# A change to a kernel

A Trainium2 kernel in raw Bass. Each change is traced through the code before it is run; then its result is given, and at the end why.

## The inputs

From the reference program:

~~~python
kernel_name = 'mk_gnn_resnorm_d4_gnn_r16_31a1ea'
~~~

The reference program's inputs, by name, type and shape:

~~~text
x: float32 [3125, 64]
src: int32 [103125]
dst: int32 [103125]
edge_attr_16: float32 [103125, 16]
edge_type_16: int32 [103125]
edge_type_4: int32 [103125]
edge_weight1: float32 [103125, 1]
L0_gnn_We: float32 [16, 64]
L0_gnn_be: float32 [64]
L0_gnn_W1: float32 [64, 64]
L0_gnn_b1: float32 [64]
L0_gnn_W2: float32 [64, 64]
L0_gnn_b2: float32 [64]
L1_gnn_We1: float32 [64, 128]
L1_gnn_as_e1: float32 [8, 16]
L1_gnn_ad_e1: float32 [8, 16]
L1_gnn_b_e1: float32 [128]
L1_gnn_bn1_g: float32 [128]
L1_gnn_bn1_b: float32 [128]
L1_gnn_We2: float32 [128, 256]
L1_gnn_as_e2: float32 [8, 32]
L1_gnn_ad_e2: float32 [8, 32]
L1_gnn_b_e2: float32 [32]
L1_gnn_Wd1: float32 [32, 128]
L1_gnn_as_d1: float32 [8, 16]
L1_gnn_ad_d1: float32 [8, 16]
L1_gnn_b_d1: float32 [128]
L1_gnn_bn2_g: float32 [128]
L1_gnn_bn2_b: float32 [128]
L1_gnn_Wd2: float32 [128, 512]
L1_gnn_as_d2: float32 [8, 64]
L1_gnn_ad_d2: float32 [8, 64]
L1_gnn_b_d2: float32 [64]
L2_gnn_W: float32 [4, 64, 64]
L2_gnn_b: float32 [4, 64]
L2_gnn_w_ih: float32 [192, 64]
L2_gnn_w_hh: float32 [192, 64]
L2_gnn_b_ih: float32 [192]
L2_gnn_b_hh: float32 [192]
L3_gnn_weight: float32 [16, 64, 64]
~~~

## The kernel

This version passes the check below. Parts that the changes do not touch are left out, as marked.

~~~python
from contextlib import ExitStack
import concourse.bass as bass
from concourse import mybir
ALU = mybir.AluOpType
ACT = mybir.ActivationFunctionType
AX = mybir.AxisListType.X
F32 = mybir.dt.float32
I32 = mybir.dt.int32
BF16 = mybir.dt.bfloat16
N, E, D = 3125, 103125, 64
NB = 25
# ... lines 12 to 17 stand in the diff
SP, SL = 116, 896
K = 13
NG = NT // K
BIG = 1.0e30
CHP = [(c, min(512, NP - c)) for c in range(0, NP, 512)]
CHUNKS = [(0, 4), (4, 4), (8, 4), (12, 1)]
NC_ = len(CHUNKS)
SW = 128 * NS
KG = 16
GR = [(c, min(KG, NT - c)) for c in range(0, NT, KG)]
# ... lines 28 to 30 left out
    def __init__(self, sem, step=1):
        self.sem, self.step, self.sent, self.taken = sem, step, 0, 0
    def one(self):
        self.sent += self.step
        return self.sem, self.step
    def now(self):
        return self.sem, self.sent
# ... lines 38 to 40 left out
def build(nc, I, out):
    with ExitStack() as ctx:
# ... lines 43 to 46 left out
        def sig(name):
            return Sig(ctx.enter_context(nc.semaphore(name)))
        def dsig(name):
            return Sig(ctx.enter_context(nc.semaphore(name)), 16)
        def dram(name, shape, dt=F32):
            return nc.dram_tensor(name, shape, dt).ap()
        ps = [ctx.enter_context(nc.psum_tensor(f"ps{i}", [128, 512], F32)) for i in range(8)]
        V, A, T = sig("dve_done"), sig("act_done"), sig("pe_done")
        t2v, t2a, a2v = sig("pe_for_dve"), sig("pe_for_act"), sig("act_for_dve")
        const = sig("pool_consts")
        ident = sb("ident", [128, 128])
        iota = sb("iota", [128, 128])
        ones = sb("ones", [1, 128])
        srcT = sb("srcT_s", [128, NT], I32)
        dstT = sb("dstT_s", [128, NT], I32)
        rel = sb("rel", [128, NT])
# ... lines 63 to 67 left out
        xT = pool[:, 0:NP]
        wl = pool[:, NP:NP + 1600]
        arena = pool[:, NP + 1600:NP + 1600 + 18716]
# ... lines 71 to 76 left out
        idx16 = acc4[:, 1, 1536:1536 + NT].bitcast(I32)
        ew = acc4[:, 1, 1536 + NT:1536 + 2 * NT]
# ... lines 79 to 81 left out
        endT = sb("endT", [128, NT])
        small = sb("small", [128, 240])
        onec = sb("onec", [128, 1])
        cfl = sb("cfl", [SP, 2])
        aux = sb("aux", [128, 2 * SP])
        frow = aux[0:8, :].rearrange("p (a q) -> p a q", a=2)
# ... lines 88 to 93 stand in the diff
        dstS = arena[0:SP, 0:SL + 2].bitcast(I32)
        srcS = arena[0:SP, 4000:4000 + SL].bitcast(I32)
        brow = arena[0:1, 2000:2000 + NT]
        cb = arena[0:SP, 3000:3016]
        ws = arena[0:SP, 8000:8000 + SL]
# ... lines 99 to 106 stand in the diff
        cmul = arena[:, 10816:10816 + NT]
        cval = arena[:, 18306:18306 + 403].bitcast(BF16)
# ... lines 109 to 117 stand in the diff
        filled, flag0, flagged, counted = dsig("cnt_filled"), dsig("flag_zeroed"), dsig("flagged"), dsig("counted")
        counted_ready = sig("counts_ready")
        lists, srcs_in, next_in = dsig("lists_in"), dsig("srcS_in"), dsig("next_in")
        srcT_in = dsig("srcT_in")
        seg_d = dram("seg_d", (NGR, 128, 129))
        slot_d = dram("slot_d", (1, 4352))
        zeroed = dsig("edge_d_zeroed")
# ... lines 125 to 135 left out
        HALVES = ((0, 403), (403, NT))
        def vector_scan(dst, src, back, init):
            v.wait_ge(*V.now())
            if back:
                v.tensor_tensor_scan(out=rv(dst), data0=rv(ne[:, :]), data1=rv(src), initial=init,
                                     op0=ALU.mult, op1=ALU.add).then_inc(*V.one())
            else:
                v.tensor_tensor_scan(out=dst, data0=ns[:, :], data1=src, initial=init,
                                     op0=ALU.mult, op1=ALU.add).then_inc(*V.one())
        def vector_carry(ends, back):
# ... lines 146 to 151 left out
            v.tensor_copy(er, ps[5][0:1, 0:SP]).then_inc(*V.one())
            v.memset(cr[:, SP - 1:SP] if back else cr[:, 0:1], 0.0).then_inc(*V.one())
            v.wait_ge(*V.now())
            if back:
                v.tensor_tensor_scan(out=rv(cr[:, 0:SP - 1]), data0=rv(frow[0:1, 1, 1:SP]), data1=rv(er[:, 1:SP]),
                                     initial=0.0, op0=ALU.mult, op1=ALU.add).then_inc(*V.one())
            else:
                v.tensor_tensor_scan(out=cr[:, 1:SP], data0=frow[0:1, 0, 0:SP - 1], data1=er[:, 0:SP - 1],
                                     initial=0.0, op0=ALU.mult, op1=ALU.add).then_inc(*V.one())
            mark["carried", back] = V.now()
            v.wait_ge(*t2v.next())
            v.tensor_copy(res, ps[6][0:SP, 0:1]).then_inc(*V.one())
            return res
        def vector_prep():
            v.memset(ones[:, :], 1.0).then_inc(*V.one())
            v.memset(onec[:, :], 1.0).then_inc(*V.one())
            v.memset(ACC[:, 0:8 * SL], 0.0).then_inc(*V.one())
            v.memset(ACC[:, 8 * SL:8 * SL + 8 * NTP], -BIG).then_inc(*V.one())
# ... lines 170 to 174 left out
            v.tensor_scalar(dst0[:, :], dst0[:, :], 0.0, float(N), ALU.max, ALU.min).then_inc(*V.one())
            v.tensor_tensor(out=ns[:, :], in0=dstS[:, 1:SL + 1], in1=dstS[:, 0:SL], op=ALU.is_equal).then_inc(*V.one())
            v.tensor_tensor(out=ne[:, :], in0=dstS[:, 1:SL + 1], in1=dstS[:, 2:SL + 2], op=ALU.is_equal).then_inc(*V.one())
            v.tensor_scalar(dstT[:, :], dstT[:, :], 0.0, float(N), ALU.max, ALU.min).then_inc(*V.one())
            v.wait_ge(*V.now())
            v.tensor_copy(brow, dstT[0:1, :]).then_inc(*V.one())
            mark["brow"] = V.now()
            v.wait_ge(*t2v.next())
            for i, (lo, hi) in enumerate(HALVES):
                v.tensor_tensor(out=rel[:, lo:hi], in0=dstT[:, lo:hi], in1=ps[i][:, 0:hi - lo],
                                op=ALU.subtract).then_inc(*V.one())
# ... lines 186 to 188 left out
            for k in range(2):
                v.tensor_copy(cb[:, 8 * k:8 * k + 8], cfl[:, k:k + 1].to_broadcast([SP, 8])).then_inc(*V.one())
            mark["cb"] = V.now()
            v.wait_ge(*t2v.next())
            v.tensor_copy(frow[:, 0:2, :].rearrange("h a p -> h (a p)"), ps[2][0:8, 0:2 * SP]).then_inc(*V.one())
            v.wait_ge(srcs_in.sem, 16)
            v.tensor_tensor(out=sf, in0=srcS, in1=dstS[:, 1:SL + 1], op=ALU.is_equal).then_inc(*V.one())
# ... lines 196 to 198 left out
            v.tensor_tensor(out=sb_, in0=sa_, in1=ne[:, :], op=ALU.mult).then_inc(*V.one())
            v.wait_ge(*V.now())
            v.tensor_tensor(out=sa_, in0=sa_, in1=sb_, op=ALU.subtract).then_inc(*V.one())
            vector_scan(sb_, sa_, True, 0.0)
            vector_scan(sb_, sa_, True, vector_carry(sb_[:, 0:1], True))
# ... lines 204 to 208 left out
            v.tensor_tensor(out=ws, in0=sb_, in1=sf, op=ALU.mult).then_inc(*V.one())
# ... lines 210 to 212 left out
            for c0, m in ((0, 4), (4, 3)):
                v.wait_ge(*t2v.next())
                v.tensor_copy(wv[:, c0:c0 + m, :],
                              ps[c0 // 4][:, 0:SP * m].rearrange("p (c q) -> p c q", q=SP)).then_inc(*V.one())
            v.wait_ge(next_in.sem, 16)
            v.tensor_tensor(out=endT[:, :], in0=dstT[:, :], in1=endT[:, :].bitcast(I32),
                            op=ALU.not_equal).then_inc(*V.one())
            v.tensor_copy(acc[0:D, 0:NP], xT[0:D, :]).then_inc(*V.one())
# ... lines 221 to 240 stand in the diff
            v.scalar_tensor_tensor(out=cidx, in0=et4, scalar=25.0, in1=cidx, op0=ALU.mult,
                                   op1=ALU.add).then_inc(*V.one())
            v.tensor_scalar(ctmp, srcT[:, :], 127, 7, ALU.bitwise_and, ALU.logical_shift_left).then_inc(*V.one())
            v.wait_ge(*V.now())
# ... lines 245 to 250 stand in the diff
            v.tensor_scalar(ctil, ctil, 7, 21, ALU.logical_shift_right, ALU.logical_shift_left).then_inc(*V.one())
            v.wait_ge(*V.now())
            v.tensor_tensor(out=cidx, in0=cidx, in1=ctmp, op=ALU.bitwise_or).then_inc(*V.one())
            v.wait_ge(*V.now())
            v.tensor_tensor(out=cidx, in0=cidx, in1=ctil, op=ALU.bitwise_or).then_inc(*V.one())
            v.memset(zero, 0.0).then_inc(*V.one())
            mark["cidx"] = V.now()
        def sync_keys():
            s.dma_start(et4, I["et4T"][:, :]).then_inc(*types_in.one())
            s.dma_start(et4S, I["et4S"][:, :]).then_inc(*types_in.one())
            s.wait_ge(*mark["keys"])
# ... lines 262 to 277 stand in the diff
        dseg = [ACC[:, 3 * ACW + 520 * j:3 * ACW + 520 * (j + 1)].rearrange("p (g c) -> p g c", c=130).bitcast(I32)
                for j in range(2)]
        fseg = [ACC[:, 3 * ACW + 1040 + 516 * j:3 * ACW + 1040 + 516 * (j + 1)].rearrange("p (g c) -> p g c", c=129)
                for j in range(2)]
        dseg_in, fseg_out = [dsig("dseg0_in"), dsig("dseg1_in")], [dsig("fseg0_out"), dsig("fseg1_out")]
        def vector_segments(j):
# ... lines 284 to 288 left out
            v.tensor_tensor(out=flags, in0=dseg[b][:, 0:n, 1:129], in1=dseg[b][:, 0:n, 0:128],
                            op=ALU.is_equal).then_inc(*V.one())
            v.wait_ge(*V.now())
            v.tensor_scalar(flags, flags, -1.0, BIG, ALU.add, ALU.mult).then_inc(*V.one())
            mark["seg", j] = V.now()
        def sync_segments(j):
            if j < NSG:
# ... lines 296 to 298 left out
                s.dma_start(dseg[j % 2][:, 0:n, :],
                            I["dstR"][SG * j:SG * j + n].rearrange("g p c -> p g c")).then_inc(*dseg_in[j % 2].one())
# ... lines 301 to 306 left out
        def sync_multiplicity(gi):
# ... lines 308 to 311 left out
                s.wait_ge(*mark["cidx"])
            if gi % 2 == 0:
                if p >= 2:
# ... lines 315 to 322 stand in the diff
            for i, (lo, hi) in enumerate(HALVES):
                mm = t.matmul(ps[i][:, 0:hi - lo], ones[0:1, 0:128], brow[:, lo:hi], start=True, stop=True)
            mm.then_inc(*t2v.one())
            t.wait_ge(*mark["cb"])
            for k in range(2):
                mm = t.transpose(ps[2][0:8, SP * k:SP * (k + 1)], cb[:, 8 * k:8 * k + 8], ident[0:SP, 0:SP])
            mm.then_inc(*t2v.one())
            cmp_, cr = small[0:SP, 236:237], small[0:1, SP:2 * SP]
            for back in (False, True):
                t.wait_ge(*mark["ends", back])
                t.transpose(ps[5][0:1, 0:SP], cmp_, ident[0:SP, 0:SP]).then_inc(*t2v.one())
                t.wait_ge(*mark["carried", back])
                t.transpose(ps[6][0:SP, 0:1], cr, ident[0:1, 0:1]).then_inc(*t2v.one())
            t.wait_ge(*mark["ws"])
            for c0, m in ((0, 4), (4, 3)):
                for c in range(c0, c0 + m):
                    mm = t.transpose(ps[c0 // 4][:, SP * (c - c0):SP * (c - c0) + SP],
                                     ws[:, 128 * c:128 * c + 128], ident[0:SP, 0:SP])
                mm.then_inc(*t2v.one())
        def gpsimd_prep():
            g.memset(ident[:, :], 0.0).then_inc(*const.one())
# ... lines 344 to 346 left out
            g.affine_select(out=ident[:, :], in_=ident[:, :], compare_op=ALU.not_equal, fill=1.0,
                            base=0, pattern=[[-1, 128]], channel_multiplier=1).then_inc(*const.one())
            g.iota(ctil, [[1, NT]], base=0, channel_multiplier=0).then_inc(*const.one())
            g.iota(node[:, :], [[128, NB]], base=0, channel_multiplier=1).then_inc(*const.one())
        def sync_prep():
            s.dma_start(srcT[:, :], I["srcT"][:, :]).then_inc(*srcT_in.one())
            s.dma_start(dstT[:, :], I["dstT"][:, :]).then_inc(*lists.one())
            s.dma_start(cst[:, :], I["cst"][:, :]).then_inc(*lists.one())
            s.dma_start(dst0[:, :], I["dst0"][:, :]).then_inc(*lists.one())
            s.dma_start(dstS, I["dstS"][:, :]).then_inc(*lists.one())
            s.dma_start(xn[:, :, :], I["x"].rearrange("(b p) f -> p b f", p=128)).then_inc(*lists.one())
            s.dma_start(xT[0:D, :], I["xT"][:, :]).then_inc(*lists.one())
            s.dma_start(srcS, I["srcS"][:, :]).then_inc(*srcs_in.one())
            s.dma_start(endT[:, :].bitcast(I32), I["dstN"][:, :]).then_inc(*next_in.one())
            s.wait_ge(*mark["zeros"])
            s.dma_start(edge_d.rearrange("(p j) h -> p (j h)", p=128),
                        ACC[:, 8 * SL:8 * SL + NTP * 8]).then_inc(*zeroed.one())
# ... lines 364 to 369 left out
        def vector_windows(gi):
            s0 = gi * K // 4 * 4
# ... lines 372 to 401 left out
        def vector_onehot(gi, oh, o, count):
# ... lines 403 to 405 left out
            v.tensor_tensor(out=oh[b], in0=count.unsqueeze(1).to_broadcast([128, K, 128]),
                            in1=rel[:, gi * K:(gi + 1) * K].unsqueeze(2).to_broadcast([128, K, 128]),
                            op=ALU.is_equal).then_inc(*o["oh"].one())
# ... lines 409 to 429 left out
        def vector_layernorm():
# ... lines 431 to 437 left out
            v.tensor_scalar(mu, mu, 1.0 / D, None, ALU.mult).then_inc(*V.one())
            v.wait_ge(*V.now())
            v.tensor_tensor(out=xn[:, :, :], in0=xn[:, :, :], in1=br(mu), op=ALU.subtract).then_inc(*V.one())
            v.wait_ge(*V.now())
            v.tensor_tensor(out=sq, in0=xn[:, :, :], in1=xn[:, :, :], op=ALU.mult).then_inc(*V.one())
# ... lines 443 to 445 left out
            v.tensor_scalar(var, var, 1.0 / D, 1e-5, ALU.mult, ALU.add).then_inc(*V.one())
# ... lines 447 to 450 left out
            v.tensor_tensor(out=xn[:, :, :], in0=xn[:, :, :], in1=br(rs), op=ALU.mult).then_inc(*V.one())
# ... lines 452 to 504 left out
        def vector_l0():
# ... lines 506 to 511 left out
            v.tensor_copy(count0, iota[:, :]).then_inc(*V.one())
            v.memset(unit0, 1.0).then_inc(*V.one())
# ... lines 514 to 518 left out
            for gi in range(NG):
# ... lines 520 to 522 left out
                v.wait_ge(arrived_l0[q].sem, 16 * K * (gi // GB0 + 1))
# ... lines 524 to 557 left out
        def sync_w0():
            s.dma_start(We[0:16, :], I["L0_gnn_We"][:, :]).then_inc(*w0.one())
            s.dma_start(We[16:17, :], I["L0_gnn_be"].unsqueeze(0)).then_inc(*w0.one())
            s.dma_start(W1, I["L0_gnn_W1"][:, :]).then_inc(*w0.one())
            s.dma_start(W2, I["L0_gnn_W2"][:, :]).then_inc(*w0.one())
            s.dma_start(b1, I["L0_gnn_b1"].unsqueeze(1)).then_inc(*w0.one())
            s.dma_start(b2, I["L0_gnn_b2"].partition_broadcast(128)).then_inc(*w0.one())
        def sync_l0():
            s.wait_ge(*mark["l0_ready"])
            s.wait_ge(*zeroed.now())
            for gi in range(NG):
# ... lines 569 to 571 left out
                s.dma_start(ea[b], I["eaT"][:, gi * K * 128:(gi + 1) * K * 128]).then_inc(*ea_in[b].one())
# ... lines 573 to 586 left out
        def sync_weights(kin, C, W_in, as_in, ad_in):
            HC = 8 * C
            s.dma_start(wl[0:kin, 0:HC], W_in[:, :]).then_inc(*gat_w.one())
            for o, x in ((512, as_in), (1024, ad_in)):
                s.dma_start(wl[:, o:o + HC], x.rearrange("h c -> (h c)").partition_broadcast(128)).then_inc(*gat_w.one())
        def vector_l0_end():
# ... lines 593 to 596 left out
            v.tensor_tensor(out=cum, in0=cum, in1=deg, op=ALU.subtract).then_inc(*V.one())
# ... lines 598 to 602 left out
            v.tensor_scalar(first2[:, :], start[:, :], 7, None, ALU.logical_shift_right).then_inc(*V.one())
            v.tensor_copy(cval, cmul).then_inc(*counted_ready.one())
# ... lines 605 to 607 left out
            v.tensor_scalar(low[:, :], start[:, :], 127, None, ALU.bitwise_and).then_inc(*V.one())
            v.memset(fpair[:, :, 0:1], 1.0).then_inc(*V.one())
            v.wait_ge(*V.now())
            v.tensor_scalar(fpair[:, :, 1], low[:, :], 0.0, None, ALU.is_equal).then_inc(*V.one())
# ... lines 612 to 626 left out
        def tensor_l0_end():
# ... lines 628 to 637 left out
            for j, b0 in enumerate(range(0, NB, 8)):
                nb = min(8, NB - b0)
                if j >= 2:
                    t.wait_ge(*mark["mlp", j - 2])
                for b in range(b0, b0 + nb):
                    mm = t.matmul(ps[2 + j % 2][:, D * (b - b0):D * (b - b0) + D], xT[0:D, 128 * b:128 * b + 128], W2,
                                  start=True, stop=True)
# ... lines 645 to 651 stand in the diff
        def gpsimd_flags():
            g.wait_ge(*flag0.now())
            g.wait_ge(*mark["fslot"])
            for b in range(NB):
# ... lines 656 to 659 left out
            g.wait_ge(*filled.now())
# ... lines 661 to 667 left out
        sync_weights(64, 16, I[L + "We1"], I[L + "as_e1"], I[L + "ad_e1"])
        barrier()
        packed, eT, mxT = sig("gat_packed"), sig("gat_eT"), sig("gat_maxT")
        logit, prob, wready = sig("gat_logit"), sig("gat_prob"), sig("gat_weighted")
        tile_mm, tile_oh, tile_out = sig("gat_tile_mm"), sig("gat_tile_oh"), sig("gat_tile_out")
        lists_g = [dsig("gat_lists0"), dsig("gat_lists1")]
        gat_d, gat_sc, gat_b = (dsig(f"gat_{x}") for x in ("dd", "sc", "bias"))
        ini_in, ini_out, ini_back = dsig("gat_ini_in"), dsig("gat_ini_out"), dsig("gat_ini_back")
        tab = dsig("gat_table")
        gat_g = [dsig(f"gat_rows{j}") for j in range(3)]
        bn_in = dsig("bn_in")
        flag_in, slot_out = dsig("flag_in"), dsig("slot_out")
        scale_mm, scaled, turned, turn_out = sig("gat_scale_mm"), sig("gat_scaled"), sig("gat_turned"), sig("gat_turn_out")
        slot_hot, slot_mm, slot_add = sig("gat_slot_hot"), sig("gat_slot_mm"), sig("gat_slot_add")
        A5 = ACC[:, :].rearrange("p (i n) -> p i n", i=5)
        CHS = [(c, min(512, SW - c)) for c in range(0, SW, 512)]
        nsum = pool[:, 16300:16300 + ACW]
        frs, grs, nrow = (ACC[0:1, SPL * j:SPL * (j + 1)] for j in (2, 3, 4))
        QS, CS = 16, SW // 16
# ... lines 687 to 692 stand in the diff
            s.wait_ge(flagged.sem, 16 * NB)
            s.wait_ge(*zeroed.now())
# ... lines 695 to 701 stand in the diff
            elif gi == 18:
                s.wait_ge(*slot_out.now())
                s.dma_start(relS[:, 0:NS], row_d[0, 0:SW].rearrange("(b p) -> p b", p=128)).then_inc(*rel_in.one())
                firsts = row_d[0, 0:SW].rearrange("(b c) -> b c", c=128)[:, 0]
                s.dma_start(first_s, firsts.partition_broadcast(128)).then_inc(*rel_in.one())
                by_seg = slot_d[0, 0:SW].rearrange("(q c) -> q c", q=QS).unsqueeze(0).to_broadcast([8, QS, CS])
                s.dma_start(neg[:, 0:CS], by_seg).then_inc(*neg_in.one())
                ends = slot_d[0, CS:CS + SW].rearrange("(q c) -> q c", q=QS)[:, 0:1].unsqueeze(0).to_broadcast([8, QS, 1])
                s.dma_start(neg[:, CS:CS + 1], ends).then_inc(*neg_in.one())
        def vector_slot_map(gi):
            if gi == 3:
                v.wait_ge(flag_in.sem, 32)
                v.tensor_tensor_scan(out=nrow, data0=onec[0:1, 0:1].to_broadcast([1, SPL]), data1=frs, initial=-1.0,
                                     op0=ALU.mult, op1=ALU.add).then_inc(*V.one())
            elif gi == 5:
                v.tensor_tensor(out=frs[:, 0:SPL - 1], in0=frs[:, 0:SPL - 1], in1=grs[:, 1:SPL],
                                op=ALU.add).then_inc(*V.one())
            elif gi == 7:
                v.wait_ge(*V.now())
                v.tensor_copy(winS[:, 0:NS], nrow[:, 0:SW].rearrange("o (b c) -> o b c", c=128)[:, :, 0]).then_inc(*V.one())
                v.tensor_scalar(grs, frs, -BIG, None, ALU.mult).then_inc(*V.one())
                mark["slot_first"] = V.now()
# ... lines 724 to 729 stand in the diff
        def gat(name, kin, C, dst, following, bn):
            HC = 8 * C
            RW = HC + 8
# ... lines 733 to 741 left out
            ht = dram(name + "_h", (NP, RW))
            dtb = dram(name + "_d", (NP, 8))
            hb = arena[:, 0:NB * RW].rearrange("p (b f) -> p b f", f=RW)
            pr = arena[0:kin, NB * RW:NB * RW + HC]
            wa = arena[0:kin, NB * RW + HC:NB * RW + HC + 16]
# ... lines 747 to 753 left out
            layer = "abcd".index(name)
# ... lines 755 to 780 left out
            def vector_table():
                v.wait_ge(*weights)
                v.wait_ge(*V.now())
                for k, vec in ((0, av), (1, dv)):
                    v.wait_ge(*V.now())
                    v.tensor_tensor(out=pr, in0=w, in1=vec[0:kin, :], op=ALU.mult).then_inc(*V.one())
# ... lines 787 to 808 left out
                v.tensor_copy(count, iota[:, :]).then_inc(*V.one())
# ... lines 810 to 818 left out
            def tensor_table():
# ... lines 820 to 836 left out
                t.transpose(ps[4][:, 448:504], fw[0:56, :], ident[0:56, 0:56]).then_inc(*t2v.one())
# ... lines 838 to 865 left out
            count, wp = ps[7][:, 0:128], ps[7][:, 128:256]
# ... lines 867 to 879 left out
            def vector_edge_onehot(c, n):
# ... lines 881 to 883 left out
                v.tensor_tensor(out=ohr[:, k:k + n, :], in0=count.unsqueeze(1).to_broadcast([128, n, 128]),
                                in1=rel[:, c:c + n].unsqueeze(2).to_broadcast([128, n, 128]),
                                op=ALU.is_equal).then_inc(*tile_oh.one())
# ... lines 887 to 892 left out
            def vector_edge_logits(gi):
# ... lines 894 to 903 left out
                v.scalar_tensor_tensor(out=e, in0=e, scalar=0.2, in1=e, op0=ALU.mult, op1=ALU.max).then_inc(*V.one())
# ... lines 905 to 911 left out
                v.tensor_tensor(out=e, in0=e, in1=ml[0:r, :], op=ALU.subtract).then_inc(*logit.one())
            def vector_edge_weights(gi):
# ... lines 914 to 917 left out
                v.tensor_tensor(out=wk, in0=pC[:, 0:8 * n].rearrange("p (k h) -> p k h", h=8),
                                in1=wsT[:, c:c + n].unsqueeze(2).to_broadcast([128, n, 8]), op=ALU.mult).then_inc(*V.one())
# ... lines 920 to 924 left out
                for c1, m in halves(gi):
                    j = c1 - c
                    for q in range(j, j + m, PIECE):
                        n_ = min(PIECE, j + m - q)
                        gv = rows[:, q:q + n_, 8:RW].rearrange("p k (h c) -> p k h c", h=8)
                        product = v.tensor_tensor(out=gv, in0=gv,
                                                  in1=wk[:, q:q + n_, :].unsqueeze(3).to_broadcast([128, n_, 8, C]),
                                                  op=ALU.mult)
# ... lines 933 to 940 left out
            def vector_pass():
                vector_edge_prepare(0)
                for gi in range(NGR):
                    vector_edge_weights(gi)
                    if gi + 1 < NGR:
# ... lines 946 to 951 stand in the diff
                a.wait_ge(logit.sem, lg0 + gi + 1)
                a.activation(e, e, ACT.Exp).then_inc(*prob.one())
            def planes(tile):
# ... lines 955 to 960 left out
            def scalar_slots(tile, reg):
                last = tile % S == S - 1 or tile == NT - 1
# ... lines 963 to 989 left out
            def tensor_turn_scores(gi):
# ... lines 991 to 994 left out
                t.transpose(eR[0:8 * n, :], sc[:, b, 0:8 * n], ident[:, :]).then_inc(*eT.one())
            def tensor_turn_back(gi):
# ... lines 997 to 1001 left out
                t.transpose(pC[:, 0:r], et[0:r, b, :], ident[0:r, 0:r]).then_inc(*mxT.one())
            def tensor_tile(tile):
# ... lines 1004 to 1012 left out
                if tile % S == S - 1 or tile == NT - 1:
                    mm.then_inc(*tile_mm.one())
            def tensor_pass():
                tensor_turn_scores(0)
                tensor_turn_back(0)
                for gi in range(NGR):
# ... lines 1019 to 1021 left out
                    for k in range(n):
                        tensor_tile(c + k)
                        if k == TURN and gi + 1 < NGR:
                            tensor_turn_scores(gi + 1)
                        if k == BACK and gi + 1 < NGR:
# ... lines 1027 to 1032 stand in the diff
                        if c >= RT and c % S == 0:
                            g.wait_ge(tile_mm.sem, tm0 + set_of(c - RT))
                        g.indirect_dma_start(
                            out=gbr[:, c % RT, 0:RW], out_offset=None, in_=ht,
                            in_offset=bass.IndirectOffsetOnAxis(ap=srcT[:, c:c + 1], axis=0)).then_inc(*gat_g[gi % 3].one())
                        if layer == 3:
                            scatter_counts(p0 + (p1 - p0) * c // NT, p0 + (p1 - p0) * (c + 1) // NT)
                g.wait_ge(*tile_out.now())
                s0 = p0 if layer < 3 else p1
                scatter_counts(s0, s0 + BESIDE)
            def gpsimd_merge():
                s0 = (p0 if layer < 3 else p1) + BESIDE
                for b in range(NS):
                    g.wait_ge(slot_mm.sem, smm0 + b + 1)
                    scatter_counts(s0 + b, s0 + b + 1)
                if layer == 3:
                    scatter_counts(s0 + NS, NT)
# ... lines 1050 to 1086 left out
            def sync_slots():
# ... lines 1088 to 1091 left out
                if dst is not None:
                    s.dma_start(small[0:C, 0:1], dst[1].unsqueeze(1)).then_inc(*gat_b.one())
                else:
                    for j, x in enumerate(bn):
                        s.dma_start(small[:, j:j + 1], x.unsqueeze(1)).then_inc(*bn_in.one())
# ... lines 1097 to 1100 left out
            def vector_wholes():
                v.memset(nsum[:, :], 0.0).then_inc(*V.one())
                v.tensor_scalar(con, neg, 0.0, None, ALU.is_equal).then_inc(*V.one())
# ... lines 1104 to 1106 left out
                v.tensor_scalar(whole[:, 2:4], whole[:, 0:2], 0.0, None, ALU.is_equal).then_inc(*V.one())
# ... lines 1108 to 1130 left out
            def vector_slots():
# ... lines 1132 to 1141 left out
                v.tensor_tensor(out=xm, in0=xm, in1=fl, op=ALU.subtract).then_inc(*V.one())
                mark["slot_x"] = V.now()
                v.wait_ge(*a2v.next())
                v.tensor_tensor(out=xw, in0=xw, in1=fac, op=ALU.mult).then_inc(*V.one())
# ... lines 1146 to 1149 left out
                v.tensor_tensor(out=fl, in0=fl, in1=xw, op=ALU.subtract).then_inc(*V.one())
# ... lines 1151 to 1155 left out
                v.tensor_tensor(out=xw, in0=fl, in1=fac, op=ALU.mult).then_inc(*V.one())
# ... lines 1157 to 1160 left out
            def tensor_slots():
# ... lines 1162 to 1166 left out
                for k in range(2):
                    t.wait_ge(*mark["ends", k])
                    t.transpose(ps[5][0:1, 0:128], fl[:, CS - 1:CS], ident[:, :])
                    t.transpose(ps[5][0:1, 128:256], fr[:, 0:1], ident[:, :]).then_inc(*ends_mm.one())
                    t.wait_ge(carried.sem, cr0 + k + 1)
                    t.transpose(ps[6][:, 0:1], crow[:, 0, 0:128], ident[0:1, 0:1])
                    t.transpose(ps[6][:, 1:2], crow[:, 1, 1:129], ident[0:1, 0:1]).then_inc(*carry_mm.one())
            def blocks(j):
                return range(4 * j, min(4 * j + 4, NS)) if 0 <= j < len(CHS) else ()
            def vector_merge():
                v.wait_ge(*V.now())
                for j in range(len(CHS) + 1):
                    if j < len(CHS):
                        c, w_ = CHS[j]
                        for i in range(NPL):
                            v.wait_ge(scale_mm.sem, sc_0 + j * NPL + i + 1)
                            x = A5[0:M, NPL - 1 - i, c:c + w_]
                            v.tensor_tensor(out=x, in0=x, in1=ps[(j * NPL + i) % 3][0:M, 0:w_],
                                            op=ALU.mult).then_inc(*scaled.one())
                    for b in blocks(j - 1):
                        if b >= 2:
                            v.wait_ge(slot_mm.sem, smm0 + b - 1)
                        v.tensor_tensor(out=shot[b % 2], in0=iota[:, :], in1=relS[:, b:b + 1].to_broadcast([128, 128]),
                                        op=ALU.is_equal).then_inc(*slot_hot.one())
# ... lines 1191 to 1258 left out
        def batchnorm():
# ... lines 1260 to 1263 left out
            def vector_bn():
# ... lines 1265 to 1272 left out
                v.tensor_scalar(p[:, 3:4], p[:, 3:4], 1.0 / N, None, ALU.mult).then_inc(*V.one())
                v.wait_ge(*V.now())
                v.tensor_scalar(x, x, p[:, 3:4], None, ALU.subtract).then_inc(*V.one())
                v.wait_ge(*V.now())
                v.tensor_tensor(out=o, in0=x, in1=x, op=ALU.mult).then_inc(*V.one())
# ... lines 1278 to 1283 left out
                v.tensor_scalar(p[:, 4:5], p[:, 4:5], 1.0 / N, 1e-5, ALU.mult, ALU.add).then_inc(*V.one())
# ... lines 1285 to 1288 left out
                v.tensor_tensor(out=p[:, 5:6], in0=p[:, 5:6], in1=p[:, 1:2], op=ALU.mult).then_inc(*V.one())
                v.memset(xT[:, N:NP], 0.0).then_inc(*V.one())
# ... lines 1291 to 1306 left out
        gat("d", 128, 64, (xT, I[L + "b_d2"]), None, None)
# ... lines 1308 to 1311 left out
        idx_in, w2 = dsig("idx_in"), dsig("w2_in")
        for dst_, src_ in ((ew, "ewT"), (idx16, "et16T")):
            s.dma_start(dst_, I[src_][:, :]).then_inc(*idx_in.one())
# ... lines 1315 to 1319 left out
        table = arena[:, 0:9600].bitcast(BF16).rearrange("p (b t k f) -> p b t k f", t=4, k=3, f=D)
        rest = [arena[:, 9600 + 256 * j:9856 + 256 * j] for j in range(2)]
        hot = [arena[:, 10112 + 128 * j:10240 + 128 * j] for j in range(2)]
        ysum = [arena[:, 10368 + 64 * j:10432 + 64 * j] for j in range(2)]
        ring = [x.bitcast(BF16).rearrange("p (j c) -> p j c", c=128) for x in (
            arena[:, 10550:13750], arena[:, 13750:16950], *(
# ... lines 1326 to 1332 stand in the diff
            s.dma_start(wc[0:D, :], I["L2_W"][:, :]).then_inc(*w2.one())
            s.dma_start(wc[D:D + 1, :], I["L2_gnn_b"].rearrange("t e -> (t e)").unsqueeze(0)).then_inc(*w2.one())
            s.dma_start(wih, I["L2_wih"][:, :]).then_inc(*w2.one())
            s.dma_start(whh, I["L2_whh"][:, :]).then_inc(*w2.one())
            s.dma_start(bih, I["L2_bih"][:, :]).then_inc(*w2.one())
            s.dma_start(bhh, I["L2_bhh"][:, :]).then_inc(*w2.one())
        def vector_l2_prep():
            v.wait_ge(*idx_in.now())
            v.scalar_tensor_tensor(out=idx16, in0=srcT[:, :], scalar=16.0, in1=idx16, op0=ALU.mult,
# ... lines 1342 to 1349 left out
        tb4 = [dsig(f"table_out{j}") for j in range(4)]
# ... lines 1351 to 1354 left out
        def vector_block(b, width, per, base):
            hb, j = block_buffers(width), b % 4
            for i, c in enumerate(range(0, width, 512)):
                if (b + i) % 2:
                    v.wait_ge(*t2v.next())
                    if b >= 4:
                        v.wait_ge(tb4[j].sem, base[j] + 16 * (b // 4))
# ... lines 1362 to 1364 left out
        def scalar_block(b, width, per, base):
            hb, j = block_buffers(width), b % 4
            for i, c in enumerate(range(0, width, 512)):
                if not (b + i) % 2:
                    a.wait_ge(*t2a.next())
                    if b >= 4:
                        a.wait_ge(tb4[j].sem, base[j] + 16 * (b // 4))
# ... lines 1372 to 1387 left out
        def vector_gate(i):
# ... lines 1389 to 1396 left out
            v.scalar_tensor_tensor(out=r, in0=ph, scalar=bhh[:, 2:3], in1=r, op0=ALU.add, op1=ALU.mult).then_inc(*V.one())
# ... lines 1398 to 1401 left out
            v.tensor_tensor(out=h, in0=h, in1=n, op=ALU.subtract).then_inc(*V.one())
            v.wait_ge(*V.now())
            v.tensor_tensor(out=h, in0=h, in1=z, op=ALU.mult).then_inc(*V.one())
# ... lines 1405 to 1407 left out
        def scalar_gate(i):
            j, c = i % 2, 256 * i
            w = min(256, NP - c)
# ... lines 1411 to 1418 left out
            a.activation(n, r, ACT.Tanh, bias=bih[:, 2:3]).then_inc(*a2v.one())
        def tensor_gate(i, s0):
            j, c = i % 2, 256 * i
# ... lines 1422 to 1428 stand in the diff
                t.matmul(o, wih[:, 64 * q:64 * q + 64], x, start=True, stop=False)
                mm = t.matmul(o, whh[:, 64 * q:64 * q + 64], h, start=False, stop=True)
            mm.then_inc(*gate2a.one())
            t.matmul(pih[0:D, 0:w], wih[:, 128:192], x, start=True, stop=True)
            t.matmul(pih[0:D, 256:256 + w], whh[:, 128:192], h, start=True, stop=True).then_inc(*gate2v.one())
        def table_stage(tb, wts, kin, width, per):
            base = [x.sent for x in tb4]
            for b in range(NB):
                vector_block(b, width, per, base)
            for b in range(NB):
                scalar_block(b, width, per, base)
# ... lines 1440 to 1443 left out
        def vector_step_pass(o, added, oh):
# ... lines 1445 to 1448 left out
            count = ps[7][:, 0:128]
            v.tensor_copy(count, iota[:, :]).then_inc(*V.one())
# ... lines 1451 to 1458 left out
        def scalar_step_pass(o, arrived, gb):
            a.wait_ge(*mark["step_ready"])
            nb = len(gb)
            for gi in range(NG):
                b = gi % nb
                a.wait_ge(arrived[b].sem, 16 * K * (gi // nb + 1))
# ... lines 1465 to 1495 left out
        def vector_row_rest(r0, b):
# ... lines 1497 to 1499 left out
            v.tensor_tensor(out=rest[b % 2].rearrange("p (t f) -> p t f", f=D),
                            in0=ps[b % 4][:, 0:256].rearrange("p (t f) -> p t f", f=D),
                            in1=table[:, b, :, 0, :], op=ALU.subtract).then_inc(*row_rest.one())
# ... lines 1503 to 1506 left out
        def vector_row_low(r0, b):
            v.wait_ge(row_mid.sem, r0 + b + 1)
            v.tensor_tensor(out=table[:, b, :, 2, :], in0=rest[b % 2].rearrange("p (t f) -> p t f", f=D),
                            in1=table[:, b, :, 1, :], op=ALU.subtract).then_inc(*row_low.one())
# ... lines 1511 to 1536 stand in the diff
                        mm = t.matmul(ps[b % 2][:, 0:192], ring[u % NR][:, i, :],
                                      table[:, j % NB, j // NB, :, :].rearrange("p k f -> p (k f)"),
                                      start=(j == 0), stop=(j == 2 * HALF - 1))
                    mm.then_inc(*half_mm.one())
# ... lines 1541 to 1550 stand in the diff
            v.tensor_tensor(out=w, in0=w, in1=ps[2 + b % 2][0:D, 0:128], op=ALU.add).then_inc(*win_add.one())
# ... lines 1552 to 1570 stand in the diff
                if b - 1 in GATE_AT:
                    vector_gate(GATE_AT[b - 1])
        TAIL = (((0, 4), NCOL - 2), ((4, 8), NCOL - 1), ((8, NB), None))
        def vector_tail(last, r0):
# ... lines 1575 to 1583 left out
        def scalar_gates(last, r0):
            for i in GATE_AT.values():
# ... lines 1586 to 1593 left out
        def tensor_tail(last, stp, r0):
            for (b0, b1), i in TAIL:
                if not last:
                    for b in range(b0, b1):
# ... lines 1598 to 1607 stand in the diff
                    vector_row_low(0, b - 1)
                if b < NB:
                    vector_row_rest(0, b)
        def scalar_first_table():
# ... lines 1612 to 1620 left out
        for stp in range(5):
            last, r0 = stp == 4, NB * (stp + 1)
            vector_counts(stp)
            vector_tail(last, r0)
            tensor_counts(stp)
            tensor_tail(last, stp, r0)
# ... lines 1627 to 1635 left out
        s.dma_start(w3, I["L3_W"][:, :]).then_inc(*w3_in.one())
# ... lines 1637 to 1641 left out
        v.tensor_scalar(acc[0:D, 0:NP], acc[0:D, 0:NP], 0.0, None, ALU.max).then_inc(*V.one())
# ... lines 1643 to 1706 left out
~~~

## The check

Each version is built for the chip and then run in the instruction-level simulator with its race detector on. The run must end, and the outputs must be finite and agree with the reference within bounds. A version can fail by a data race, a semaphore race, a deadlock, NaN or inf, wrong values, a read of memory that it has not written, or a refusal by the build. The simulator fills memory that was never written with NaN and refuses most reads of bytes that still belong to an earlier tile.

## Change 1, to the kernel above

~~~diff
--- before.py
+++ after.py
@@ -12,6 +12,7 @@
 NP = NB * 128
 ACW = NP + 128
 NS = 31
+NS2 = 28
 HALF = 50
 NT = 806
 NTP = 812
@@ -88,6 +89,7 @@
         node = sb("node", [128, NB], I32)
         relS = small[:, 208:240]
         winS = aux[0:1, 100:132].bitcast(I32)
+        rel2, pidx, win2 = pool[:, 21830:21830 + NS2], pool[:, 21860:21861], pool[0:1, 21870:21870 + NS2].bitcast(I32)
         first2, low = aux[:, 0:NB].bitcast(I32), aux[:, NB:2 * NB].bitcast(I32)
         fpair = aux[:, 50:100].rearrange("p (b k) -> p b k", k=2)
         ne = arena[0:SP, 9000:9000 + SL]
@@ -99,8 +101,8 @@
         sf, sa_, sb_ = (arena[0:SP, 5000 + SL * j:5000 + SL * (j + 1)] for j in range(3))
         wv = wsT[:, :].rearrange("p (q c) -> p c q", c=7)
         edge_d = dram("edge_d", (128 * NTP, 8))
-        cnt_d = dram("cnt_d", (NS << 21, 1), BF16)
-        cnt4 = cnt_d.rearrange("(b p j c) o -> b p (j c o)", b=NS, p=128, c=128)
+        cnt_d = dram("cnt_d", (NS2 << 21, 1), BF16)
+        cnt4 = cnt_d.rearrange("(b p j c) o -> b p (j c o)", b=NS2, p=128, c=128)
         key_d = dram("key_d", (SP, SL))
         flag_d = dram("flag_d", (4096, 2))
         cidx = arena[:, 17500:17500 + NT].bitcast(I32)
@@ -109,9 +111,11 @@
         keyT = arena[:, 10010:10010 + NT]
         et4 = arena[:, 11622:11622 + NT].bitcast(I32)
         ctmp = arena[:, 12428:12428 + NT].bitcast(I32)
+        dlow = arena[:, 15750:15750 + SL].bitcast(I32)
         ctil = arena[:, 13234:13234 + NT].bitcast(I32)
         et4S = arena[0:SP, 14040:14040 + SL].bitcast(I32)
         krow = [ACC[:, ACW * (1 + j):ACW * (1 + j) + 2 * K * 128] for j in range(2)]
+        same = [arena[:, 11622 + 256 * j:11622 + 256 * (j + 1)] for j in range(7)]
         zero = arena[:, 14950:15750].bitcast(BF16)
         types_in, key_out = dsig("types_in"), dsig("key_out")
         krow_in = [dsig("krow0_in"), dsig("krow1_in")]
@@ -221,20 +225,19 @@
             v.wait_ge(*const.now())
         def vector_keys():
             v.wait_ge(types_in.sem, 32)
-            d3 = dstS[:, 1:SL + 1].rearrange("p (c e) -> p c e", e=128)
-            k3 = sf.rearrange("p (c e) -> p c e", e=128)
-            v.tensor_tensor(out=k3, in0=d3, in1=d3[:, :, 0:1].to_broadcast([SP, 7, 128]),
-                            op=ALU.subtract).then_inc(*V.one())
+            v.tensor_scalar(dlow[0:SP, 0:SL], dstS[:, 1:SL + 1], 511, None, ALU.bitwise_and).then_inc(*V.one())
             v.scalar_tensor_tensor(out=sa_, in0=srcS, scalar=4.0, in1=et4S, op0=ALU.mult,
                                    op1=ALU.add).then_inc(*V.one())
             v.wait_ge(*V.now())
-            v.scalar_tensor_tensor(out=sf, in0=sf, scalar=12800.0, in1=sa_, op0=ALU.mult,
+            v.scalar_tensor_tensor(out=sf, in0=dlow[0:SP, 0:SL], scalar=12800.0, in1=sa_, op0=ALU.mult,
                                    op1=ALU.add).then_inc(*V.one())
             mark["keys"] = V.now()
             v.scalar_tensor_tensor(out=keyT, in0=srcT[:, :], scalar=4.0, in1=et4, op0=ALU.mult,
                                    op1=ALU.add).then_inc(*V.one())
             v.wait_ge(*V.now())
-            v.scalar_tensor_tensor(out=keyT, in0=rel[:, :], scalar=12800.0, in1=keyT, op0=ALU.mult,
+            v.tensor_scalar(dlow[:, 0:NT], dstT[:, :], 511, None, ALU.bitwise_and).then_inc(*V.one())
+            v.wait_ge(*V.now())
+            v.scalar_tensor_tensor(out=keyT, in0=dlow[:, 0:NT], scalar=12800.0, in1=keyT, op0=ALU.mult,
                                    op1=ALU.add).then_inc(*V.one())
             v.tensor_scalar(cidx, srcT[:, :], 7, None, ALU.logical_shift_right).then_inc(*V.one())
             v.wait_ge(*V.now())
@@ -245,6 +248,8 @@
             v.tensor_tensor(out=cidx, in0=cidx, in1=ctmp, op=ALU.bitwise_or).then_inc(*V.one())
             v.wait_ge(*V.now())
             v.tensor_scalar(cidx, cidx, 7, None, ALU.logical_shift_left).then_inc(*V.one())
+            v.tensor_scalar(ctil, ctil, 1, None, ALU.logical_shift_right).then_inc(*V.one())
+            v.wait_ge(*V.now())
             v.tensor_tensor(out=ctil, in0=ctil, in1=dstT[:, :], op=ALU.add).then_inc(*V.one())
             v.wait_ge(*V.now())
             v.tensor_scalar(ctmp, ctil, 127, None, ALU.bitwise_and).then_inc(*V.one())
@@ -262,16 +267,19 @@
             s.dma_start(key_d, sf).then_inc(*key_out.one())
             s.wait_ge(*mark["zeros"])
             s.dma_start(flag_d.rearrange("(p j) o -> p (j o)", p=128), ACC[:, 4096:4160]).then_inc(*flag0.one())
-        count0, unit0 = ps[5][:, 0:128], ps[5][:, 128:256]
+        count0, unit0 = ps[5][:, 0:128], ps[5][:, 128:384]
         def vector_multiplicity(gi):
             p = gi // 2
             if gi % 2 == 0:
                 v.wait_ge(krow_in[p % 2].sem, 16 * (p // 2 + 1))
             for k in range(K):
                 c = gi * K + k
-                row = krow[p % 2][:, 128 * (c - 2 * p * K):128 * (c - 2 * p * K) + 128]
-                count = v.scalar_tensor_tensor(out=row, in0=row, scalar=keyT[:, c:c + 1], in1=unit0, op0=ALU.is_equal,
-                                               op1=ALU.mult, accum_out=cmul[:, c:c + 1])
+                q = c // 2 - p * K
+                if gi and k == 0:
+                    v.wait_ge(*V.now())
+                row = krow[p % 2][:, 256 * q:256 * q + 256]
+                count = v.scalar_tensor_tensor(out=row if c % 2 else same[k // 2], in0=row, scalar=keyT[:, c:c + 1],
+                                               in1=unit0, op0=ALU.is_equal, op1=ALU.mult, accum_out=cmul[:, c:c + 1])
             count.then_inc(*V.one())
             mark["cmul", gi] = V.now()
         SG, NSG = 4, (NGR + 3) // 4
@@ -315,8 +323,9 @@
                     s.wait_ge(*mark["cmul", 2 * p - 3])
                 row = key_d.rearrange("p j -> (p j)")[gi * K * 128:(gi + 2) * K * 128]
                 s.dma_start(krow[p % 2], row.partition_broadcast(128)).then_inc(*krow_in[p % 2].one())
-                s.dma_start(cnt4[gi // 2][:, 0:2 * HALF * 128].rearrange("p (r c) -> p r c", r=8),
-                            zero.unsqueeze(1).to_broadcast([128, 8, 1600])).then_inc(*filled.one())
+                if p < NS2:
+                    s.dma_start(cnt4[p][:, 0:2 * HALF * 128].rearrange("p (r c) -> p r c", r=8),
+                                zero.unsqueeze(1).to_broadcast([128, 8, 1600])).then_inc(*filled.one())
         def tensor_prep():
             t.wait_ge(*const.now())
             t.wait_ge(*mark["brow"])
@@ -645,7 +654,10 @@
                 mm.then_inc(*t2v.one())
         EARLY, BESIDE, MERGED, LATE = 25, 48, NS, 24
         def scatter_counts(c0, c1):
-            for c in range(c0, c1):
+            for i in range(c0, c1):
+                c = 2 * i if i < NT // 2 else 2 * i - NT + 1
+                if i == NT // 2:
+                    g.wait_ge(*counted.now())
                 g.indirect_dma_start(
                     out=cnt_d, out_offset=bass.IndirectOffsetOnAxis(ap=cidx[:, c:c + 1], axis=0),
                     in_=cval[:, c:c + 1], in_offset=None).then_inc(*counted.one())
@@ -687,6 +699,10 @@
         neg = pool[:, 22045:22045 + CS + 1]
         first_s, row_d = pool[:, 13000:13000 + NS], dram("row_d", (1, SPL))
         neg_in, rel_in = dsig("neg_in"), dsig("rel_in")
+        pair_dst, pair_no = pool[:, 13100:13100 + NT].bitcast(I32), pool[:, 13910:13910 + NT // 2].bitcast(I32)
+        pair_s, passed = pool[:, 14320:14320 + NT // 2], pool[:, 14730:14730 + NT // 2]
+        upto, upto0 = pool[:, 15140:15140 + NS2], pool[:, 15170:15170 + NS2]
+        pair_in, pair_nos = dsig("pair_first_in"), sig("pair_numbers")
         part_in, share_out = dsig("slot_parts_in"), dsig("shares_out")
         ends_mm, carry_mm, carried = sig("slot_ends"), sig("slot_carries_mm"), sig("slot_carries")
         def sync_slot_map():
@@ -695,7 +711,9 @@
             s.dma_start(frs, flag_d[0:SPL, 0:1].rearrange("s o -> o s")).then_inc(*flag_in.one())
             s.dma_start(grs, flag_d[0:SPL, 1:2].rearrange("s o -> o s")).then_inc(*flag_in.one())
         def sync_slot_rows(gi):
-            if gi == 10:
+            if gi == 0:
+                s.dma_start(pair_dst, I["dstT"][0, :].partition_broadcast(128)).then_inc(*pair_in.one())
+            elif gi == 10:
                 s.wait_ge(*mark["slot_first"])
                 s.dma_start(slot_d[0:1, 0:SPL], grs).then_inc(*slot_out.one())
                 s.dma_start(row_d, nrow).then_inc(*slot_out.one())
@@ -724,6 +742,28 @@
             elif gi == 24:
                 v.wait_ge(rel_in.sem, 32)
                 v.tensor_tensor(out=relS[:, 0:NS], in0=relS[:, 0:NS], in1=first_s, op=ALU.subtract).then_inc(*V.one())
+        def vector_pair_slots(gi):
+            b = gi - 10
+            if gi == 8:
+                v.wait_ge(*V.now())
+                v.scalar_tensor_tensor(out=passed[:, 0:128], in0=ident[:, :], scalar=1.0, in1=iota[:, :], op0=ALU.mult,
+                                       op1=ALU.mult, accum_out=pidx).then_inc(*V.one())
+            elif gi == 9:
+                v.wait_ge(*pair_in.now())
+                v.wait_ge(*pair_nos.now())
+                v.tensor_tensor(out=pair_s, in0=pair_dst[:, ::2], in1=pair_no, op=ALU.add).then_inc(*V.one())
+            elif 0 <= b < NS2:
+                for less, least, sums in ((0, pidx, upto), (1, onec[:, 0:1], upto0)):
+                    v.wait_ge(*V.now())
+                    v.scalar_tensor_tensor(out=passed[:, 1:], in0=pair_s[:, 1:], scalar=float(less - 128 * b), in1=least.to_broadcast(
+                        [128, NT // 2 - 1]), op0=ALU.add, op1=ALU.is_le, accum_out=sums[:, b:b + 1]).then_inc(*V.one())
+            elif b == NS2:
+                v.wait_ge(*V.now())
+                v.scalar_tensor_tensor(out=win2, in0=iota[0:1, 0:NS2], scalar=128.0, in1=upto0[0:1, :], op0=ALU.mult,
+                                       op1=ALU.subtract).then_inc(*V.one())
+                v.tensor_tensor(out=rel2, in0=upto0, in1=upto, op=ALU.subtract).then_inc(*V.one())
+                v.wait_ge(*V.now())
+                v.tensor_scalar(rel2, rel2, pidx, None, ALU.add).then_inc(*V.one())
         PLANES = {16: (72, 2, 64), 32: (100, 3, 64), 64: (106, 5, 96)}
         BK = (0, 1, 2, 3, 5, 6, 7)
         STORES = ((0, 8), (8, 8), (16, 8), (24, 1))
@@ -946,6 +986,7 @@
                         vector_edge_prepare(gi + 1)
                     if layer == 0:
                         vector_slot_map(gi)
+                        vector_pair_slots(gi)
             def scalar_exp(gi):
                 b, (c, n) = gi % 2, GR[gi]
                 e = et[0:8 * n, b, :]
@@ -1027,6 +1068,8 @@
                             tensor_turn_back(gi + 1)
             def gpsimd_pass():
                 g.wait_ge(*tab.now())
+                if layer == 0:
+                    g.iota(pair_no, [[1, NT // 2]], base=0, channel_multiplier=0).then_inc(*pair_nos.one())
                 for gi in range(NGR):
                     c0, n = GR[gi]
                     for c in range(c0, c0 + n):
@@ -1326,7 +1369,7 @@
                 ACC[:, 2 * ACW + 3200 * j:2 * ACW + 3200 * (j + 1)] for j in range(4)))]
         NR = len(ring)
         cnt_in = [dsig(f"cnt{j}_in") for j in range(NR)]
-        REACH = (NT + 126) // 128 + 1
+        REACH = (NT // 2 + 126) // 128 + 1
         GATE_AT = {2 * i + 2 + REACH: i for i in range(NCOL - 2)}
         half_mm, y_sum, merge_mm, win_add = sig("half_mm"), sig("slot_sum"), sig("merge_mm"), sig("window_add")
         def sync_l2_prep():
@@ -1422,7 +1465,7 @@
             w = min(256, NP - c)
             h, x = xT[0:D, c:c + w], acc[0:D, c:c + w]
             prz, pih = ps[4 + 2 * j], ps[5 + 2 * j]
-            t.wait_ge(win_add.sem, s0 + min(2 * i + 1 + REACH, NS))
+            t.wait_ge(win_add.sem, s0 + min(2 * i + 1 + REACH, NS2))
             if i >= 2:
                 t.wait_ge(*mark["rn", i - 2])
             for q, o in ((0, prz[0:D, 0:w]), (1, prz[0:D, 256:256 + w])):
@@ -1511,26 +1554,26 @@
         def sync_counts(stp):
             if stp == 0:
                 s.wait_ge(*counted.now())
-            for q in range(2 * NS):
-                u = 2 * NS * stp + q
+            for q in range(2 * NS2):
+                u = 2 * NS2 * stp + q
                 if u >= NR:
                     s.wait_ge(half_mm.sem, u - NR + 1)
                 s.dma_start(ring[u % NR],
                             cnt4[q // 2][:, (q % 2) * HALF * 128:(q % 2 + 1) * HALF * 128].rearrange(
                                 "p (j c) -> p j c", c=128)).then_inc(*cnt_in[u % NR].one())
         def tensor_merge(stp, b):
-            m = NS * stp + b
+            m = NS2 * stp + b
             t.wait_ge(y_sum.sem, m + 1)
             if b >= 2:
                 t.wait_ge(win_add.sem, m - 1)
             t.matmul(ps[2 + b % 2][0:D, 0:128], ysum[b % 2], hot[b % 2], start=True, stop=True).then_inc(*merge_mm.one())
         def tensor_counts(stp):
             t.wait_ge(row_low.sem, NB * (stp + 1))
-            for b in range(NS):
+            for b in range(NS2):
                 if b >= 2:
-                    t.wait_ge(y_sum.sem, NS * stp + b - 1)
+                    t.wait_ge(y_sum.sem, NS2 * stp + b - 1)
                 for h in range(2):
-                    u = 2 * (NS * stp + b) + h
+                    u = 2 * (NS2 * stp + b) + h
                     t.wait_ge(cnt_in[u % NR].sem, 16 * (u // NR + 1))
                     for i in range(HALF):
                         j = HALF * h + i
@@ -1541,10 +1584,10 @@
                     if h == 0 and b:
                         tensor_merge(stp, b - 1)
                 if b in GATE_AT:
-                    tensor_gate(GATE_AT[b], NS * stp)
-            tensor_merge(stp, NS - 1)
+                    tensor_gate(GATE_AT[b], NS2 * stp)
+            tensor_merge(stp, NS2 - 1)
         def vector_window(stp, b, reg):
-            v.wait_ge(merge_mm.sem, NS * stp + b + 1)
+            v.wait_ge(merge_mm.sem, NS2 * stp + b + 1)
             if win_add.sent:
                 v.wait_ge(*win_add.now())
             w = acc[0:D, bass.ds(reg, 128)]
@@ -1552,19 +1595,19 @@
         def vector_counts(stp):
             v.memset(acc[0:D, :], 0.0).then_inc(*V.one())
             v.wait_ge(*V.now())
-            for b in range(NS + 1):
-                if b < NS:
+            for b in range(NS2 + 1):
+                if b < NS2:
                     if b >= 2:
-                        v.wait_ge(merge_mm.sem, NS * stp + b - 1)
-                    v.tensor_tensor(out=hot[b % 2], in0=iota[:, :], in1=relS[:, b:b + 1].to_broadcast([128, 128]),
+                        v.wait_ge(merge_mm.sem, NS2 * stp + b - 1)
+                    v.tensor_tensor(out=hot[b % 2], in0=iota[:, :], in1=rel2[:, b:b + 1].to_broadcast([128, 128]),
                                     op=ALU.is_equal).then_inc(*V.one())
-                    v.wait_ge(half_mm.sem, 2 * (NS * stp + b + 1))
+                    v.wait_ge(half_mm.sem, 2 * (NS2 * stp + b + 1))
                     v.tensor_reduce(out=ysum[b % 2], in_=ps[b % 2][:, 0:192].rearrange("p (k f) -> p f k", k=3),
                                     axis=AX, op=ALU.add).then_inc(*y_sum.one())
                 if b % 16 == 1:
-                    n = min(16, NS - b + 1)
+                    n = min(16, NS2 - b + 1)
                     _, regs = nc.values_load_multi_w_load_instructions(
-                        winS[0:1, b - 1:b - 1 + n], engines=[mybir.EngineType.DVE], min_val=0, max_val=NP,
+                        win2[0:1, b - 1:b - 1 + n], engines=[mybir.EngineType.DVE], min_val=0, max_val=NP,
                         skip_runtime_bounds_check_because="node numbers of slots, counted up from 0")
                 if b:
                     vector_window(stp, b - 1, regs[(b - 1) % 16])
@@ -1598,10 +1641,10 @@
                         if b % 2 == 0:
                             t.wait_ge(*mark["h", b // 2])
                         if b == 2:
-                            t.wait_ge(win_add.sem, NS * (stp + 1))
+                            t.wait_ge(win_add.sem, NS2 * (stp + 1))
                         tensor_row(r0, b)
                 if i is not None:
-                    tensor_gate(i, NS * stp)
+                    tensor_gate(i, NS2 * stp)
         def vector_first_table():
             for b in range(NB + 1):
                 if b:
~~~

### Trace

**Step 1. Hunks in order.**
- Constants: `NS2 = 28`. New views in `pool`: `rel2` at 21830:21858, `pidx` at 21860, `win2` at 21870:21898.
- `cnt_d` and `cnt4` shrink to 28 slots.
- `dlow` is arena 15750:16646. `same` is seven views in arena 11622:13414.
- `vector_keys`: keys use `dst & 511`, and `ctil` is halved.
- `unit0` widens to `ps[5][:, 128:384]`. `vector_multiplicity` counts over 256-key rows.
- The zero fill is limited to `p < NS2`. `scatter_counts` does even tiles, a wait, then odd tiles.
- New buffers: `pair_dst`, `pair_no`, `pair_s`, `passed`, `upto`, `upto0`. New semaphores: `pair_in`, `pair_nos`.
- A DMA is added in `sync_slot_rows(0)`, the function `vector_pair_slots` is added to `vector_pass`, and an iota is added to `gpsimd_pass`.
- `REACH` moves to `NT // 2`; `tensor_gate`, `sync_counts`, `tensor_merge`, `tensor_counts`, `vector_window`, `vector_counts` and `tensor_tail` move to `NS2`, `rel2` and `win2`.

**Step 2. Does 28 slots hold every position?** A position is `dst + (c >> 1)`. The largest is 3125 + 402 = 3527, and 28·128 = 3584. `cidx` carries `ctil >> 7` shifted by 21, so its top slot is 27 and stays below `NS2 << 21`. Pairs are sorted by dst, so a later pair with an equal dst gets a larger position and two pairs never share one. This closes.

**Step 3. Keys.** 511·12800 + 12799 = 6,553,599, which is below 2^24, so fp32 holds it exactly. `dlow[0:SP, 0:SL]` is written, then `v.wait_ge(*V.now())` precedes its read. The rewrite as `dlow[:, 0:NT]` follows a second `V.now()` wait, and another precedes the keyT read. `ctil` is shifted, waited on, then added to. Arena 15750:16646 lies between `zero` (ending at 15750) and `cidx` (starting at 17500). The bitwise operands are I32 on both sides.

**Step 4. Multiplicity loop.** gi=0 has c=0..12. c=0 gives q=0 and writes `same[0]`. c=1 gives q=0 and writes `row` in place, after c=0 has read it. c=12 gives q=6 and `same[6]`.
gi=1, k=0 has c=13, q=6, in place, behind a `V.now()` wait. Its even tiles sit at k=1,3,..,11 and use `same[0..5]`.
gi=61 ends at c=805: p=30, q=402−390=12, columns 3072:3328 of a 3328-column row.
Within one gi each `same[j]` is written once, and across gi the wait orders the rewrite. `cval` holds at most 256, exact in bf16. Whether a hidden layer-0 buffer overlaps arena 11622:13414 is in lines left out.

**Step 5. Could the even and odd scatters collide?** The two tiles of a pair may name the same element. At i = 403, `g.wait_ge(*counted.now())` waits for 403 increments of 16, all issued earlier on that queue. The DMA page of the Trainium skill states that the full count means the data has landed. i=402 maps to c=804, i=403 to c=1, i=805 to c=805. This is ordered.

**Step 6. Fill.** p runs 0..30 and slots 0..27 are filled once each. `filled.now()` follows the smaller number sent. No count disagrees.

**Step 7. The new slot map arithmetic.** `pidx` sums ident·iota, giving p. `upto[b]` counts pairs i≥1 with `pair_s − 128b ≤ p`, and `upto0` counts those with `pair_s ≤ 128b`. `win2 = 128b − upto0`, and `rel2 = p + upto0 − upto`. For b=0, p=0 both are the first node. b=27 falls at gi=37 and the closing branch at gi=38, while NGR = 51. Each pass over `passed` is preceded by a `V.now()` wait. The values are right if `pair_dst` and `pair_no` are present.

**Step 8. Who guarantees that `pair_dst` is present?** The reader at gi=9 is `v.wait_ge(*pair_in.now())`, and `now()` is `return self.sem, self.sent`, the number sent when the Python line executes. The writer is `s.dma_start(pair_dst, ...).then_inc(*pair_in.one())` in `sync_slot_rows(0)`. The question is which function is traced first.

`sync_slot_rows(10)` executes `s.wait_ge(*mark["slot_first"])`, and that mark is set only in `vector_slot_map(7)`. `vector_slot_map` is called from `vector_pass`, a plain loop over gi with no sync call in it. So the whole of `vector_pass` is traced before the sync function reaches gi=10. A sync loop running from gi=0 to 10 in one function is therefore traced after it. The older neighbours agree: `v.wait_ge(flag_in.sem, 32)` and `v.wait_ge(rel_in.sem, 32)` give their counts as numbers.

At gi=9 `pair_in.sent` is thus 0, and the wait is `wait_ge(sem, 0)`, which is met at once. The caller of `sync_slot_rows` is in lines left out, so this rests on the mark.

**Step 9. Is the DMA ordered by anything else?** No other printed line waits on `pair_in`. Later DMAs on the sync queue may be waited for by the vector side. Still, the wait on `pair_in` does not itself order the write of pool 13100:13906 and the read `pair_dst[:, ::2]`.

**Step 10. The same question for `pair_nos`.** The iota is in `gpsimd_pass`, which itself reads `tile_out.now()`, a count produced by the edge pass. That suggests it too is traced after `vector_pass`, making this wait 0 as well. The iota does precede gathers whose completion the vector side probably awaits, so this one is less certain.

**Step 11. Remaining consumers.** `rel2` and `win2` sit at arena 17030:17098, above the ring's end at 16950 and below `neg` at 17245. In `vector_counts` n = min(16, 28−b+1): 16 at b=1, 12 at b=17. Semaphore bases all use `NS2`. `tensor_tail` and the gates match at 28 per step. REACH = 529//128 + 1 = 5.

**Step 12. Weighing.** The arithmetic and the ring counts hold. The read of `pair_dst` is the likely fault: its wait is built with a count of 0. In time the DMA would probably land long before gi=9, so the values could well be right, but the wait on `pair_in` does not order the two accesses. The forecast is that the race detector reports `pair_dst` (or `pair_no`) as a data race. A lesser possibility is that a hidden trace order makes the counts nonzero.

Verdict before the run: it fails with a data race (chance of passing: 22 in 100).

### Result

The version failed with a data race.

~~~text
RaceCondition: Single-core race (core 0)
READ(pool) without proper synchronization with prior op WRITE(pool) which is Pool instruction #899, but this READ is only synchronized with Pool instructions through #10.
Prior Instruction I-27449 :  PL Iota wait:S[gat_table]>=64 out=[dt.int32@pool_set+13910:[[23516, 128], [1, 403]]] pattern=[[1, 403]] base=0 channel_multiplier=0  update:S[pair_numbers]++1
Current Instruction I-15361 : DVE TensorTensor wait:S[pair_numbers]>=0 out=[dt.float32@pool_set+14320:[[23516, 128], [1, 403]]] in=[dt.int32@pool_set+13100:[[23516, 128], [2, 403]], dt.int32@pool_set+13910:[[23516, 128], [1, 403]]] op=AluOpType.add  update:S[dve_done]++1
~~~

## Trying a fix

Step 10 found this: the `Iota`, Pool instruction #899, writes `pool` at 13910, `pair_no`, while the DVE `TensorTensor` waits only for `pair_numbers` >= 0. Step 8 gives `pair_in` the same slip; here both counts are written as numbers.

~~~diff
--- before.py
+++ after.py
@@ -750,6 +750,6 @@
                                        op1=ALU.mult, accum_out=pidx).then_inc(*V.one())
             elif gi == 9:
-                v.wait_ge(*pair_in.now())
-                v.wait_ge(*pair_nos.now())
+                v.wait_ge(pair_in.sem, 16)
+                v.wait_ge(pair_nos.sem, 1)
                 v.tensor_tensor(out=pair_s, in0=pair_dst[:, ::2], in1=pair_no, op=ALU.add).then_inc(*V.one())
             elif 0 <= b < NS2:
~~~

One DMA sends `pair_in` 16 and one iota sends `pair_nos` 1, both in layer 0, so the waits now count both writers wherever they are traced. The iota waits only for `tab`, and the DMA comes at gi 0, before the sync side waits for `slot_first`, so a deadlock is unlikely. The main risk is a later fault that this one hid: `rel2` and `win2` must survive the remaining layers in `pool`, whose hidden users cannot be checked. Chance of passing: 77 in 100.

The patched version passed the check.

The run confirms the two literal counts together; `pair_in`'s count was not tested alone, and the patched version was not run on a chip. The patch cures the fault: each wait now covers its one writer, and nothing of the change is given up. That the DMA is sent in layer 0 only is likely but not shown, since the caller of `sync_slot_rows` is left out.

## Why change 1 failed

A wait built with `now()` takes `return self.sem, self.sent` at the moment its Python line runs, so it covers only increments traced before it. The rule comes from the code: a function traced earlier than its producer cannot take the count from `now()`, while a count written as a number does not depend on that order. The older neighbours do so, as in `v.wait_ge(flag_in.sem, 32)`; before the change there was no `pair_no` or `pair_dst` to protect.

The Trainium skill's architecture page says that the engines run in parallel and synchronize only through semaphores, so a wait for 0 supplies no order on a chip either. Whether a chip would read stale numbers is not run; the iota is issued before the pass's gathers, so timing may hide it.

The trace in hindsight. Step 8 decided it, though it argued from `pair_in` and rested on the mark because the caller is left out. Step 10 carried the argument to `pair_nos` as "less certain", and that is the pair reported. Step 12 ranked `pair_dst` first and kept `pair_no` in parentheses. The first run settles the trace order for `pair_nos`, and that the gathers supplied no order the checker accepts; it does not show `pair_in`'s value, so step 9's claim about `pair_dst` is neither borne out nor refuted.

Steps 8 and 10 hold as the deciding ones. Steps 4, 8, 9 and 10 rested partly on left-out lines; in the check, the patched version clears step 4's doubt about an overlap in the arena.

To carry over. When a change adds a wait built from a running count of the increments sent so far, such as `now()`, check that the matching increment is traced earlier in the Python build; if the producer's function is traced later, the wait does not count that increment and does not itself order the read after it.
